# A change to a kernel

A Trainium2 kernel in Tile. Each change is traced through the code before it is run; then its result is given, and at the end why.

## The inputs

The reference program's inputs, by name, type and shape:

~~~text
L0_attn_x: float32 [8, 1024, 256]
L0_attn_W_kv_down: float32 [256, 128]
L0_attn_W_k_up: float32 [128, 256]
L0_attn_W_v_up: float32 [128, 256]
L0_attn_W_q: float32 [256, 256]
L0_attn_W_q_rope: float32 [256, 32]
L0_attn_W_k_rope: float32 [128, 32]
L0_attn_W_o: float32 [256, 256]
L0_ffn_wqkv: float32 [2, 256, 1536]
L0_ffn_q_scale: float32 [2, 64]
L0_ffn_k_scale: float32 [2, 64]
L0_ffn_wo: float32 [2, 512, 256]
L0_ffn_ln_g: float32 [2, 256]
L0_ffn_ln_b: float32 [2, 256]
L0_ffn_w1: float32 [2, 256, 1364]
L0_ffn_b1: float32 [2, 1364]
L0_ffn_w2: float32 [2, 682, 256]
L0_ffn_b2: float32 [2, 256]
~~~

## The kernel

This version passes the check below. Parts that the changes do not touch are left out, as marked.

~~~python
import itertools
import math
from contextlib import ExitStack
import numpy as np
import concourse.bass as bass
import concourse.tile as tile
from concourse import mybir
from concourse._compat import with_exitstack
from concourse.masks import make_identity
F32 = mybir.dt.float32
AF = mybir.ActivationFunctionType
ALU = mybir.AluOpType
AX = mybir.AxisListType
PSUM = bass.MemoryType.PSUM
P = 128
D = 256
T = 1024
NT = T // P
EPS = 1e-5
MASKED = 1e30
TOP = 3e38
NH, HD, DR = 16, 16, 32
NPAIR = NH // 2
KD = HD + DR
# ... lines 25 to 29 left out
DEPTH, HEADS, DH, WINDOW = 2, 8, 64, 128
# ... lines 31 to 34 left out
CH = 512
# ... lines 36 to 38 left out
        self.nc, self.pattern, self.n = nc, pattern, 0
    def __call__(self, out, in_):
        to = self.pattern[self.n % len(self.pattern)]
# ... lines 42 to 74 left out
):
    nc = tc.nc
    B = x.shape[0]
    const = ctx.enter_context(tc.tile_pool(name="const", bufs=1))
    dram = ctx.enter_context(tc.tile_pool(name="dram", bufs=1, space=bass.MemoryType.DRAM))
    ident = const.tile([P, P], F32, name="ident")
    make_identity(nc, ident)
    half = const.tile([P, 16], F32, name="half")
# ... lines 83 to 106 left out
                ps = psum.tile([P, 512], F32, tag="mm", name=f"psn{b}_{g}_{c}")
# ... lines 108 to 110 left out
    def mla(ctx: ExitStack, verdict):
        wp = ctx.enter_context(tc.tile_pool(name="w_mla", bufs=1))
        p1 = ctx.enter_context(tc.tile_pool(name="p1", bufs=1))
# ... lines 114 to 116 left out
        late = ctx.enter_context(tc.tile_pool(name="late", bufs=1))
        small = ctx.enter_context(tc.tile_pool(name="small1", bufs=2))
        pscore = ctx.enter_context(tc.tile_pool(name="pscore", bufs=2, space=PSUM))
        pacc = ctx.enter_context(tc.tile_pool(name="pacc", bufs=1, space=PSUM))
        psum = ctx.enter_context(tc.tile_pool(name="psum1", bufs=2, space=PSUM))
# ... lines 122 to 156 left out
        for dst, src, plain in ((wqr, wqrope, (1, 1, 0, 0)), (wkr, wkrope.unsqueeze(1), (1, 0, 1, 0))):
# ... lines 158 to 177 left out
        vs = []
        for i in range(2):
# ... lines 180 to 182 left out
            vs.append(t)
        ers = [late.tile([P, 1280 + 2048 * c], F32, name=f"er{c}") for c in range(2)]
        most = wp.tile([P, B * 12], F32, name="most")
        least = wp.tile([P, B * 12], F32, name="least")
        class Batch:
# ... lines 188 to 192 left out
            def statistics(self, n, part):
# ... lines 194 to 210 left out
                self.found.append((mv, rstd))
            def normalise(self, n, part):
                mv, rstd = self.found[n]
                if part == 0:
                    if n == 0:
                        self.xn = []
                    self.xn.append(p1.tile([P, 4, D], F32, tag="xn", name=f"xn{self.b}_{n}", bufs=3))
                xn = self.xn[n]
                for i in (2 * part, 2 * part + 1):
                    nc.vector.tensor_scalar(
                        xn[:, i, :], self.x[:, 4 * n + i, :], mv[:, i, 0:1], rstd[:, i : i + 1],
                        ALU.subtract, ALU.mult,
                    )
            def turn(self, n):
                if n == 0:
                    self.xnT = p1.tile([P, 2, T], F32, tag="xnT", name=f"xnT{self.b}")
                for c in range(2):
                    ps = psum.tile([P, 512], F32, tag="mm", name=f"psn{self.b}_{n}_{c}")
# ... lines 229 to 231 left out
            def dense(self, name, ws, rhs, n, c):
                if c == 0:
                    self.sums[name, n] = psum.tile([P, 512], F32, tag="mm", name=f"{name}{self.b}_{n}")
                ps = self.sums[name, n]
                times(ps, ws[c], rhs[c][:, HALF[n]], c == 0, c == len(ws) - 1)
                return self.sums.pop((name, n)) if c == len(ws) - 1 else None
            def down(self, n, c):
                if n == c == 0:
                    self.xnc = [self.xnT[:, 0, :], self.xnT[:, 1, :]]
                    self.ckvT = p1.tile([P, T], F32, tag="ckvT", name=f"ckvT{self.b}")
# ... lines 242 to 244 left out
            def rope_q(self, n, c):
                if n == c == 0:
                    self.rq = p1.tile([P, T], F32, tag="rq", name=f"rq{self.b}")
                ps = self.dense("psrq", [wqr[:, 0, :], wqr[:, 1, :]], self.xnc, n, c)
                if ps is not None:
                    nc.vector.tensor_tensor(self.rq[:, HALF[n]], ps, tab[:, 0, HALF[n]], ALU.mult)
            def rope_k(self, n):
                if n == 0:
                    self.rk = p1.tile([P, T], F32, tag="rk", name=f"rk{self.b}")
                ps = self.dense("psrk", [wkr[:, 0, :]], [self.ckvT], n, 0)
                nc.vector.tensor_tensor(self.rk[:, HALF[n]], ps, tab[:, 1, HALF[n]], ALU.mult)
            def query(self, m, n, c):
                if m == 0 and n == 1 and c == 0:
                    self.q = of[self.b % 2].tile([P, 2, T], F32, tag="q", name=f"q{self.b}")
                ps = self.dense(f"psq{m}_", [wq[:, 0, m, :], wq[:, 1, m, :]], self.xnc, n, c)
                if ps is not None:
                    on_a(self.q[:, m, HALF[n]], ps)
            def keys(self, m, n):
                if n == 0:
                    if m == 0:
                        self.k = []
                    for e in range(2):
                        g = 2 * m + e
                        self.k.append(of[self.b % 2].tile([P, T], F32, tag=f"k{g}", name=f"k{self.b}_{g}"))
                ps = self.dense(f"psk{m}_", [wk[:, m, :]], [self.ckvT], n, 0)
                for e in range(2):
                    nc.scalar.activation(
                        self.k[2 * m + e][:, HALF[n]], ps, AF.Identity, scale=mask[:, e : e + 1]
                    )
            def value(self, g):
                self.v = vs[self.b % 2]
                ps = psum.tile([P, 512], F32, tag="mm", name=f"psv{self.b}_{g}")
# ... lines 277 to 283 left out
            def block(self, c, kb):
                q0 = max(c * 512, kb * P)
                w = (c + 1) * 512 - q0
# ... lines 287 to 291 left out
                return q0, w, ers[c][:, at : at + w]
            def rotary(self, c, kb):
                q0, w, er = self.block(c, kb)
                ps = psum.tile([P, 512], F32, tag="mm", name=f"psR{self.b}_{c}_{kb}")
                times(ps[:, :w], self.rk[:, kb * P : (kb + 1) * P], self.rq[:, q0 : q0 + w], True, True)
                n = 12 * self.b + 8 * (1 - c) + kb
                nc.scalar.activation(er, ps[:, :w], AF.Exp, scale=SCALE, accum_out=most[:, n : n + 1])
                nc.vector.tensor_reduce(least[:, n : n + 1], er, AX.X, ALU.min)
                if q0 == kb * P:
                    nc.gpsimd.affine_select(
                        out=er[:, :P], in_=er[:, :P], pattern=[[1, P]],
                        compare_op=ALU.is_ge, fill=0.0, base=0, channel_multiplier=-1,
                    )
            def start(self):
                b = self.b
                self.onat = late.tile([P, NT, NH, HD], F32, tag="onat", name=f"onat{b}")
                self.rs = small.tile([P, NT, NH], F32, tag="rs", name=f"rs{b}")
                self.acc = {}
            def scores(self, key, parts):
                two = [pscore.tile([P, 2, 512], F32, tag="sc", name=f"sc{self.b}_{key}_{i}") for i in range(2)]
                lo = 0
                for c, g, kb in parts:
                    q0, w, _ = self.block(c, kb)
                    for n in range(4):
                        rows = slice(32 * n, 32 * n + 32)
                        nc.tensor.matmul(
                            two[n // 2][:, n % 2, lo : lo + w], self.k[g][rows, kb * P : (kb + 1) * P],
                            self.q[rows, g // 2, q0 : q0 + w], start=True, stop=True,
                        )
                    lo += w
                pts = []
                for i, sc in enumerate(two):
                    pt = late.tile([P, 2, 512], F32, tag="pt", name=f"pt{self.b}_{key}_{i}", bufs=6)
                    nc.scalar.activation(pt, sc, AF.Exp, scale=SCALE)
                    pts.append(pt)
                return pts
            def turned(self, parts, pts):
# ... lines 329 to 333 left out
                er = er.unsqueeze(1)
                for pt in pts:
                    t = pt.rearrange("p j (s w) -> p (j s) w", w=w)
                    nc.vector.tensor_tensor(t, t, er.to_broadcast([P, 1024 // w, w]), ALU.mult)
            def values(self, parts, pts):
                lo, ended = 0, []
                for c, g, kb in parts:
                    q0, w, _ = self.block(c, kb)
                    if kb == 0:
                        self.acc[g] = pacc.tile([P, 512], F32, tag=f"acc{g % 2}", name=f"acc{self.b}_{c}_{g}")
                    for n in range(4):
                        h = 4 * g + n
                        nc.tensor.matmul(
                            self.acc[g][32 * n : 32 * n + 32, q0 - c * 512 :],
                            self.v[:, kb, h * VW : h * VW + 32], pts[n // 2][:, n % 2, lo : lo + w],
                            start=(kb == 0), stop=(kb == 4 * c + 3),
                        )
                    lo += w
                    if kb == 4 * c + 3:
                        oT = late.tile([P, 512], F32, tag="oaT", name=f"oaT{self.b}_{c}_{g}", bufs=2)
                        on_a(oT, self.acc.pop(g))
                        ended.append((c, g, oT))
                return ended
            def finished(self, c, g, oT):
                ps = psum.tile([P, 4, 4, 32], F32, tag="mm", name=f"pst{self.b}_{c}_{g}")
                for i in range(4):
                    flip(ps[:, i].rearrange("p h d -> p (h d)"), oT[:, i * P : (i + 1) * P])
                r = self.rs[:, 4 * c : 4 * c + 4, 4 * g : 4 * g + 4]
                nc.vector.reciprocal(r, ps[:, :, :, HD])
                nc.vector.tensor_tensor(
                    self.onat[:, 4 * c : 4 * c + 4, 4 * g : 4 * g + 4, :], ps[:, :, :, :HD],
                    r.unsqueeze(3).to_broadcast([P, 4, 4, HD]), ALU.mult,
                )
            def out_turn(self, t):
                if t == 4:
                    self.oTs, self.adds = {}, {}
                elif t == 0:
                    verdict(self.rs.rearrange("p t h -> p (t h)"), f"a{self.b}")
                ps = psum.tile([P, 4, P], F32, tag="mm", name=f"pso{self.b}_{t}")
                for i in range(4):
                    flat = self.onat[:, t + i // 2].rearrange("p h d -> p (h d)")
                    flip(ps[:, i, :], flat[:, (i % 2) * P : (i % 2 + 1) * P])
                self.oTs[t] = late.tile([P, 4, P], F32, tag="oT", name=f"oT{self.b}_{t}", bufs=2)
                on_a(self.oTs[t], ps)
            def out_add(self, t, i):
                if i == 0:
                    self.adds[t] = psum.tile([P, 2, D], F32, tag="mm", name=f"psx{self.b}_{t}")
                ps = self.adds[t]
                for c in range(2):
                    times(ps[:, i], self.oTs[t][:, 2 * i + c, :], wout[:, c, :], c == 0, c == 1)
                if i == 1:
                    del self.oTs[t], self.adds[t]
                    two = slice(t, t + 2)
# ... lines 387 to 389 left out
        def at(step, who, name, *args):
            beside.setdefault(step, []).append((who, name, args))
        for step, who, *what in (
            (0, 1, "load"), (0, 0, "query", 1, 1, 0), (0, 0, "query", 1, 1, 1),
            (1, 0, "value", 2),
            (2, 0, "keys", 1, 0),
            (3, 0, "keys", 1, 1), (3, 1, "statistics", 0, 0),
# ... lines 397 to 404 left out
            (12, 0, "rotary", 0, 2), (12, 1, "turn", 0), (12, 1, "normalise", 1, 0),
# ... lines 406 to 408 left out
            (16, 1, "turn", 1),
# ... lines 410 to 416 left out
            (24, 1, "keys", 0, 0), (24, 1, "value", 0),
            (25, 1, "value", 1),
            (26, 1, "keys", 0, 1),
# ... lines 420 to 428 left out
        ):
            at(step, who, *what)
        batches = [Batch(b) for b in range(B)]
        def do(b, step, only=(-1, 0, 1)):
            for who, name, args in beside.get(step, []):
                if who in only and 0 <= b + who < B:
                    getattr(batches[b + who], name)(*args)
        units = []
        for c in (1, 0):
            for g in (0, 2):
                k0 = 4 * c
                units += [[(c, i, kb)] for kb in range(k0 + 1) for i in (g, g + 1)]
                units.append([(c, g, k0 + 2), (c, g + 1, k0 + 2)])
                units += [[(c, i, k0 + 1), (c, i, k0 + 3)] for i in (g, g + 1)]
        for step in range(len(units)):
            do(-1, step)
        E = mybir.EngineType
        line, done = [], []
        with tc.manual_schedule(engines={E.PE, E.DVE, E.Activation, E.Pool}):
            for b in range(B + 1):
                for step in range(len(units) if b < B else 9):
                    if b < B:
                        if step == 0:
                            batches[b].start()
                        line.append((batches[b], units[step], batches[b].scores(step, units[step])))
                    if len(line) > 1 or b == B:
                        for bt, unit, pts in line[-2 : -1] if b < B else line[-1:] if step == 0 else []:
                            bt.turned(unit, pts)
                    ended = []
                    if len(line) > 2 or b == B and line:
                        bt, unit, pts = line.pop(0)
                        ended = [(bt, e) for e in bt.values(unit, pts)]
                    if done:
                        bt, e = done.pop(0)
                        bt.finished(*e)
                    done += ended
                    do(b, step)
        ok = small.tile([P, 2, B * 12], F32, tag="okr", name="okr", bufs=1)
        nc.vector.tensor_scalar(ok[:, 0, :], most, TURN, None, ALU.is_le)
        nc.vector.tensor_scalar(ok[:, 1, :], least, 1 / TURN, None, ALU.is_ge)
        verdict.add(ok.rearrange("p m n -> p (m n)"), "turn")
    ST = CH // P
    NF = HID // P
    FULL = NF * P
    REST = HID - FULL
    def local(ctx: ExitStack, verdict):
        wa = ctx.enter_context(tc.tile_pool(name="w_att", bufs=1))
        small = ctx.enter_context(tc.tile_pool(name="small3", bufs=4))
        px = ctx.enter_context(tc.tile_pool(name="l_x", bufs=3))
        pxT = ctx.enter_context(tc.tile_pool(name="l_xT", bufs=2))
# ... lines 479 to 485 stand in the diff
        ones = p1.tile([P, 32], F32, name="ones_l")
        nc.gpsimd.memset(ones, 1.0)
        rest_hid = p1.tile([P, CH], F32, name="rest_hid")
        nc.gpsimd.memset(rest_hid, 0.0)
        nc.gpsimd.memset(rest_hid[32:64], 1.0)
        stats = p1.tile([P, 2, B * DEPTH * NT], F32, name="stats")
        xs = [dram.tile([P, NT, D], F32, tag=f"xs{b}", name=f"xs{b}") for b in range(B)]
        ys = [dram.tile([T + 1, D], F32, tag=f"y{i}", name=f"y{i}") for i in range(3)]
        zero = p1.tile([1, P], F32, name="zero")
        nc.gpsimd.memset(zero, 0.0)
        for y in ys:
            nc.sync.dma_start(y[0:1, P:], zero)
        H = DH // 2
        def load_attention(l):
            w = {}
            w["qkv"] = wa.tile([P, 2, 3 * INNER], F32, tag="qkv", name=f"l_qkv{l}")
            nc.sync.dma_start(w["qkv"], wqkv[l].rearrange("(c p) e -> p c e", p=P))
            for name, src in (("cos", xpos_cos), ("sin", xpos_sin)):
                w[name] = wa.tile([P, NT, 2, DH], F32, tag=name, name=f"l_{name}{l}")
                nc.scalar.dma_start(w[name], src)
                f = wa.tile([P, 2, DH], F32, tag=f"f{name}", name=f"l_f{name}{l}")
                for i, sc_ in enumerate((q_scale, k_scale)):
# ... lines 508 to 512 left out
                nc.vector.tensor_tensor(
                    w[name], w[name], f.unsqueeze(1).to_broadcast([P, NT, 2, DH]), ALU.mult
                )
            return w
        def load_o(l):
            w = wa.tile([P, 4, D], F32, tag="o", name=f"l_o{l}")
            for g in range(2):
                for j in range(4):
                    h = 4 * g + j
                    nc.sync.dma_start(
                        w[32 * j : 32 * j + 32, 2 * g : 2 * g + 2],
                        wo[l, h * DH : (h + 1) * DH].rearrange("(a p) e -> p a e", a=2),
# ... lines 525 to 563 left out
        def load_x2(b, n):
            xt = p1.tile([P, ST, D], F32, tag="x2", name=f"x2_{b}_{n}")
# ... lines 566 to 578 left out
        def normalise(t, found):
            mv, rstd = found
            for i in range(ST):
                nc.vector.tensor_scalar(
                    t[:, i, :], t[:, i, :], mv[:, i, 0:1], rstd[:, i : i + 1], ALU.subtract, ALU.mult
                )
        def turn(dst, off, t, key, w=None):
            for c in range(2):
                ps = psum.tile([P, CH], F32, tag="mm", name=f"pst{key}_{c}")
                for i in range(ST):
                    nc.tensor.transpose(ps[:, i * P : (i + 1) * P], t[:, i, c * P : (c + 1) * P], ident)
                if w is None:
                    evac(dst[:, c, off : off + CH], ps)
                else:
                    nc.scalar.activation(
                        dst[:, c, off : off + CH], ps, AF.Identity, scale=w["gain"][:, c : c + 1],
                        bias=w["shift"][:, c : c + 1],
                    )
        def stream(b, l):
            xs_ = px.tile([P, NT, D], F32, tag="xs", name=f"xs{b}_{l}")
            parts = [slice(ST * n, ST * n + ST) for n in range(NCH)]
# ... lines 600 to 611 left out
            for n in range(NCH):
                turn(xT, 1 + n * CH, xs_[:, parts[n]], f"s{b}_{l}_{n}")
                yield xs_, xT
        qT = p1.tile([P, 4, T], F32, name="qT")
# ... lines 616 to 618 left out
        turns = itertools.cycle(pairs)
        class Pass:
            def __init__(self, n, l, b, w, x_, xT):
                self.n, self.l, self.b, self.w, self.x_, self.xT = n, l, b, w, x_, xT
                self.y = ys[n % 3]
                self.hs, self.rot, self.vs, self.kTs, self.pts, self.oTs = {}, {}, {}, {}, {}, {}
            def key(self, i):
                return f"{self.b}_{self.l}_{i}"
            def left(self, i):
                return (self.xT[:, 0, 1 + i * P : 1 + (i + 1) * P], self.xT[:, 1, i * P : (i + 1) * P])
            def qk(self, i):
                key, w = self.key(i), self.w
                A, S = w["cos"], w["sin"]
                qk = next(turns).rearrange("p (n j) (m d) -> p n (j m) d", n=2, d=DH)
                for n in range(2):
                    for c in range(2):
                        nc.tensor.matmul(
                            qk[:, n].rearrange("p h d -> p (h d)"), self.left(i)[c],
                            w["qkv"][:, c, n * INNER : (n + 1) * INNER], start=(c == 0), stop=(c == 1),
                        )
                sq = p1.tile([P, 2, HEADS, DH], F32, tag="sq", name=f"sq{key}")
                nc.scalar.activation(sq, qk, AF.Square)
                t1 = p1.tile([P, 2, HEADS, DH], F32, tag="t1", name=f"t1{key}", bufs=3)
                nc.vector.tensor_tensor(t1, qk, A[:, i].unsqueeze(2).to_broadcast([P, 2, HEADS, DH]), ALU.mult)
                t2 = p1.tile([P, 2, HEADS, DH], F32, tag="t2", name=f"t2{key}")
                for lo, hi in ((0, H), (H, 0)):
                    nc.vector.tensor_tensor(
                        t2[:, :, :, lo : lo + H], qk[:, :, :, hi : hi + H],
                        S[:, i, :, lo : lo + H].unsqueeze(2).to_broadcast([P, 2, HEADS, H]), ALU.mult,
                    )
                ss = small.tile([P, 2, HEADS], F32, tag="ss", name=f"ss{key}")
                nc.vector.tensor_reduce(ss, sq, AX.X, ALU.add)
                nc.vector.tensor_scalar(ss, ss, 1e-24, None, ALU.max)
                rn = small.tile([P, 2, HEADS], F32, tag="rn", name=f"rn{key}")
                rsqrt(rn.rearrange("p i h -> p (i h)"), ss.rearrange("p i h -> p (i h)"), 2 * HEADS)
                nc.gpsimd.tensor_tensor(t1, t1, t2, ALU.add)
                nc.gpsimd.tensor_tensor(t1, t1, rn.unsqueeze(3).to_broadcast([P, 2, HEADS, DH]), ALU.mult)
                self.rot[i] = t1
            def v(self, i):
                key = self.key(i)
                pv = psum.tile([P, INNER], F32, tag="mm", name=f"pv{key}")
                for c in range(2):
                    nc.tensor.matmul(
                        pv, self.left(i)[c], self.w["qkv"][:, c, 2 * INNER :], start=(c == 0), stop=(c == 1)
# ... lines 663 to 727 stand in the diff
                    oTs[i // 2] = p2.tile([P, 4, 2 * P], F32, tag="oT", name=f"oT{key}")
                at = self.n * NT + i
# ... lines 730 to 740 stand in the diff
                two = slice(2 * n, 2 * n + 2)
                ps = psum.tile([P, 2, D], F32, tag="mm", name=f"psw{key}_{n}")
                for i in range(2):
                    for c in range(4):
                        nc.tensor.matmul(
                            ps[:, i, :], oT[:, c, i * P : (i + 1) * P], self.w["o"][:, c, :],
                            start=(c == 0), stop=(c == 3),
                        )
                nc.vector.tensor_tensor(x_[:, two], ps, x_[:, two], ALU.add)
                rows = slice(2 * n * P, (2 * n + 2) * P)
                nc.sync.dma_start(y[rows, :P].rearrange("(t p) d -> p t d", p=P), x_[:, two, :P])
                rows = slice(2 * n * P + 1, (2 * n + 2) * P + 1)
                nc.sync.dma_start(y[rows, P:].rearrange("(t p) d -> p t d", p=P), x_[:, two, P:])
                m, o = divmod(2 * n + 2, ST)
                if o == 0:
                    self.hs[m - 1] = p2.tile([P, ST, D], F32, tag="h", name=f"h{key}_{m - 1}")
                    rows = slice((m - 1) * CH, m * CH)
                    nc.sync.dma_start(self.hs[m - 1], y[rows].rearrange("(t p) d -> p t d", p=P))
        passes = [(l, b) for l in range(DEPTH) for b in range(B)]
        made = {}
        chunks = [(n, m) for n in range(len(passes)) for m in range(NCH)]
        ds, found = {}, {}
        def look_at_chunk(k):
            if k < len(chunks):
                n, m = chunks[k]
                found[k] = statistics(made[n].hs[m], f"h{made[n].key(m)}")
        def norm_chunk(k):
            if k < len(chunks):
                n, m = chunks[k]
                normalise(made[n].hs[m], found.pop(k))
        def turn_chunk(k, w):
            if k < len(chunks):
                n, m = chunks[k]
                ds[k] = p2.tile([P, 2, CH], F32, tag="d", name=f"d{made[n].key(m)}")
                turn(ds[k], 0, made[n].hs.pop(m), f"h{made[n].key(m)}", w)
        def mlp():
# ... lines 777 to 783 left out
            for k, (q, n) in enumerate(chunks):
                l, b, x_ = made[q].l, made[q].b, made[q].x_
                key = made[q].key(n)
                d = ds.pop(k)
                def up(i):
                    ps = psum.tile([P, CH], F32, tag="mm", name=f"ag{key}_{i}")
# ... lines 790 to 792 left out
                hid = p1.tile([P, NF, CH], F32, tag="hid", name=f"hid{key}")
                for i in range(NF):
# ... lines 795 to 798 left out
                    nc.vector.scalar_tensor_tensor(
                        hid[:, i, :], a, w["b1"][:, 2 * i : 2 * i + 1], ge, ALU.add, ALU.mult
# ... lines 801 to 804 left out
                last = slice(2 * NF, 2 * NF + 1)
                nc.scalar.activation(
                    ge[:REST], both[64 : 64 + REST], AF.Gelu, bias=w["b1"][64 : 64 + REST, last]
                )
                nc.vector.scalar_tensor_tensor(
                    rest_hid[:REST], both[:REST], w["b1"][:REST, last], ge[:REST], ALU.add, ALU.mult
# ... lines 811 to 815 left out
                for g in range(ST // 2):
                    two = slice(ST * n + 2 * g, ST * n + 2 * g + 2)
                    ps = psum.tile([P, 2, D], F32, tag="mm", name=f"psy{key}_{g}")
                    for t in range(2):
                        cols = slice((2 * g + t) * P, (2 * g + t + 1) * P)
                        for i in range(NF + 1):
                            left = hid[:, i, cols] if i < NF else rest_hid[:, cols]
                            nc.tensor.matmul(ps[:, t, :], left, w["2"][:, i, :], start=(i == 0), stop=(i == NF))
                    nc.vector.tensor_tensor(x_[:, two], ps, x_[:, two], ALU.add)
                    part = slice(ST * n + 2 * g, ST * n + 2 * g + 2)
                    if l + 1 < DEPTH:
                        nc.sync.dma_start(xs[b][:, part], x_[:, part])
                    else:
                        rows = slice(n * CH + 2 * g * P, n * CH + (2 * g + 2) * P)
                        both = xt[:, 2 * g : 2 * g + 2]
                        nc.vector.tensor_tensor(both, x_[:, part], both, ALU.add)
                        nc.sync.dma_start(out[b, rows].rearrange("(t p) d -> p t d", p=P), both)
                    if g == 0:
                        norm_chunk(k + 1)
                        yield
                    else:
                        if k + 1 < len(chunks) and made[chunks[k + 1][0]].l > l:
                            w = load_mlp(l + 1)
                        turn_chunk(k + 1, w)
                yield
        LAG = 11
        windows = len(passes) * NT
        streams = {}
        def ahead(n):
            if n < len(passes):
                l, b = passes[n]
                if n not in streams:
                    streams[n] = stream(b, l)
                return next(streams[n])
        w = load_attention(0)
        for _ in range(3 + NCH):
            first = ahead(0)
        ready = {0: first}
# ... lines 854 to 864 stand in the diff
                n, i = divmod(step, NT)
                if step < windows and i == 0:
                    l, b = passes[n]
                    if n and b == 0:
                        o = w["o"]
                        w = load_attention(l)
                        w["o"] = o
                    made[n] = Pass(n, l, b, w, *ready.pop(n))
# ... lines 873 to 891 stand in the diff
                    each(step, "v", 0)
                if i >= NT - 5 and step < windows:
                    got = ahead(n + 1)
                    if got:
                        ready[n + 1] = got
            for _ in units:
                pass
        ok = p1.tile([P, 2, B * DEPTH * NT], F32, name="okl")
        for m, top in enumerate((HIGH, 1 / LOW)):
            nc.vector.tensor_scalar(ok[:, m, :], stats[:, m, :], top, None, ALU.is_le)
        verdict.add(ok.rearrange("p m n -> p (m n)"), "local")
    def general_mla(ctx: ExitStack):
        wp = ctx.enter_context(tc.tile_pool(name="w_mla", bufs=1))
        xp = ctx.enter_context(tc.tile_pool(name="x_mla", bufs=2))
        p1 = ctx.enter_context(tc.tile_pool(name="p1", bufs=1))
        p2 = ctx.enter_context(tc.tile_pool(name="p2", bufs=2))
        small = ctx.enter_context(tc.tile_pool(name="small1", bufs=4))
        psum = ctx.enter_context(tc.tile_pool(name="psum1", bufs=3, space=PSUM))
        evac = Evacuate(nc, "va")
        def load_x(b):
            xt = xp.tile([P, NT, D], F32, tag="x", name=f"x{b}")
            for g in range(2):
# ... lines 914 to 930 left out
        with nc.allow_non_contiguous_dma(reason="weights, once"):
            for c in range(2):
                rows = slice(c * P, (c + 1) * P)
                for j in range(2):
                    o = j * 64 + HD
                    nc.sync.dma_start(wqa[:, c, o : o + DR], W_q_rope[rows, :])
                    nc.sync.dma_start(wqb[:, c, o : o + HR], W_q_rope[rows, HR:])
                    nc.sync.dma_start(wqb[:, c, o + HR : o + DR], W_q_rope[rows, :HR])
# ... lines 939 to 962 left out
        nc.gpsimd.affine_select(
            out=mask[:, T - P :], in_=mask[:, T - P :], pattern=[[-1, P]], compare_op=ALU.is_ge,
            fill=MASKED, base=0, channel_multiplier=1,
        )
        def rope(dst, wa, wb, rhs, scale, name):
            k = len(rhs)
            for n in range(2):
                cols = slice(n * 512, (n + 1) * 512)
                parts = []
                for w, tab, s in ((wa, cosT, "a"), (wb, sinT, "b")):
                    ps = psum.tile([P, 512], F32, tag="mm", name=f"ps{name}{s}{n}")
# ... lines 974 to 976 left out
                    nc.vector.scalar_tensor_tensor(r, ps, scale, tab[:, cols], ALU.mult, ALU.mult)
                    parts.append(r)
                nc.gpsimd.tensor_tensor(dst[:, cols], parts[0], parts[1], ALU.add)
        for b in range(B):
            xnT = p2.tile([P, 2, T], F32, tag="xnT", name=f"xnT{b}")
            norm_transposed(xt, xnT, 0, p2, "xn", small, psum, evac, f"a{b}")
            ckvT = p2.tile([P, T], F32, tag="ckvT", name=f"ckvT{b}")
            for n in range(2):
                cols = slice(n * 512, (n + 1) * 512)
                ps = psum.tile([P, 512], F32, tag="mm", name=f"psc{b}_{n}")
                for c in range(2):
                    nc.tensor.matmul(ps, wkvd[:, c, :], xnT[:, c, cols], start=(c == 0), stop=(c == 1))
                evac(ckvT[:, cols], ps)
# ... lines 990 to 995 left out
            for g in range(NT // 2):
                ps = psum.tile([P, 512], F32, tag="mm", name=f"psv{b}_{g}")
# ... lines 998 to 1002 left out
                evac(v[:, 2 * g : 2 * g + 2, :].rearrange("p a d -> p (a d)"), ps)
            nxt = load_x(b + 1) if b + 1 < B else None
            onat = p1.tile([P, NT, D], F32, tag="onat", name=f"onat{b}")
            for pr in range(NPAIR):
                qp = p2.tile([P, T], F32, tag="qp", name=f"qp{b}_{pr}")
                kp = p2.tile([P, T], F32, tag="kp", name=f"kp{b}_{pr}")
                for n in range(2):
                    cols = slice(n * 512, (n + 1) * 512)
                    ps = psum.tile([P, 512], F32, tag="mm", name=f"psk{b}_{pr}_{n}")
                    nc.tensor.matmul(ps, wk[:, pr, :], ckvT[:, cols], start=True, stop=True)
                    nc.vector.tensor_tensor(kp[:, cols], ps, rk[:, cols], ALU.add)
                    ps = psum.tile([P, 512], F32, tag="mm", name=f"psq{b}_{pr}_{n}")
# ... lines 1015 to 1018 left out
                    nc.vector.scalar_tensor_tensor(qp[:, cols], ps, QS, rq[:, cols], ALU.mult, ALU.add)
                acc = psum.tile([P, NT, 2, HD], F32, tag="acc", name=f"acc{b}_{pr}", bufs=1)
                sums = small.tile([P, NT, 2], F32, tag="sums", name=f"sums{b}_{pr}")
                for qt in range(NT):
                    nk = (qt + 1) * P
                    scs = []
                    for j in range(2):
                        rows = slice(64 * j, 64 * j + KD)
                        sc = psum.tile([P, T], F32, tag="big", name=f"sc{b}_{pr}_{qt}_{j}", bufs=2)
                        for k0 in range(0, nk, 512):
                            k1 = min(nk, k0 + 512)
                            nc.tensor.matmul(
                                sc[:, k0:k1], qp[rows, qt * P : nk], kp[rows, k0:k1], start=True, stop=True
                            )
                        scs.append(sc)
                    for j, sc in enumerate(scs):
                        h = 2 * pr + j
                        key = f"{b}_{h}_{qt}"
                        pt = p2.tile([P, T], F32, tag="p", name=f"p{key}", bufs=3)
                        low = small.tile([P, 1], F32, tag="low", name=f"low{key}")
                        nc.vector.tensor_tensor_reduce(
                            out=pt[:, :nk], in0=sc[:, :nk], in1=mask[:, T - nk :], scale=1.0, scalar=TOP,
                            op0=ALU.add, op1=ALU.min, accum_out=low,
                        )
                        nc.scalar.activation(
                            pt[:, :nk], pt[:, :nk], AF.Exp, bias=low, scale=-1.0,
                            accum_out=sums[:, qt, j : j + 1],
                        )
                        for g0 in range(0, qt + 1, 4):
                            g1 = min(qt + 1, g0 + 4)
                            ps = psum.tile([P, 512], F32, tag="mm", name=f"pst{key}_{g0}")
                            for kb in range(g0, g1):
                                nc.tensor.transpose(
                                    ps[:, (kb - g0) * P : (kb - g0 + 1) * P],
                                    pt[:, kb * P : (kb + 1) * P], ident,
                                )
                            pT = p2.tile([P, 512], F32, tag="pT", name=f"pT{key}_{g0}", bufs=4)
                            evac(pT[:, : (g1 - g0) * P], ps[:, : (g1 - g0) * P])
                            for kb in range(g0, g1):
                                nc.tensor.matmul(
                                    acc[:, qt, j, :], pT[:, (kb - g0) * P : (kb - g0 + 1) * P],
                                    v[:, kb, h * HD : (h + 1) * HD], start=(kb == 0), stop=(kb == qt),
                                )
                rs = small.tile([P, NT, 2], F32, tag="rs", name=f"rs{b}_{pr}")
                nc.vector.reciprocal(rs, sums)
                nc.vector.tensor_tensor(
                    onat[:, :, pr * 2 * HD : (pr + 1) * 2 * HD].rearrange("p t (j d) -> p t j d", j=2),
                    acc, rs.unsqueeze(3).to_broadcast([P, NT, 2, HD]), ALU.mult,
                )
            for t in range(NT):
                ps = psum.tile([P, 512], F32, tag="mm", name=f"pso{b}_{t}")
                for c in range(2):
                    nc.tensor.transpose(ps[:, c * P : (c + 1) * P], onat[:, t, c * P : (c + 1) * P], ident)
                oT = p2.tile([P, 2, P], F32, tag="oT", name=f"oT{b}_{t}")
                evac(oT.rearrange("p c t -> p (c t)"), ps[:, :D])
                ps = psum.tile([P, 512], F32, tag="mm", name=f"psx{b}_{t}")
# ... lines 1075 to 1080 left out
    def load_layer(l, wf):
# ... lines 1082 to 1109 left out
        W.append(w)
    def load_tables(wf, tmp):
        raw = {}
        for name, src in (("cos", xpos_cos), ("sin", xpos_sin)):
            raw[name] = tmp.tile([P, NT, 2, DH], F32, name=f"x{name}")
            nc.sync.dma_start(raw[name], src)
        H = DH // 2
        for l in range(DEPTH):
            s = tmp.tile([P, 2, DH], F32, name=f"sc{l}")
            r = tmp.tile([P, 2, DH], F32, name=f"scr{l}")
# ... lines 1120 to 1123 left out
            for name, f in (("cos", s), ("sin", r)):
                W[l][name] = wf.tile([P, NT, 2, DH], F32, name=f"{name}{l}")
                nc.vector.tensor_tensor(
                    W[l][name], raw[name], f.unsqueeze(1).to_broadcast([P, NT, 2, DH]), ALU.mult
                )
    def general_local(ctx: ExitStack):
        p1 = ctx.enter_context(tc.tile_pool(name="f1", bufs=1))
        p2 = ctx.enter_context(tc.tile_pool(name="f2", bufs=2))
        p3 = ctx.enter_context(tc.tile_pool(name="f3", bufs=3))
        small = ctx.enter_context(tc.tile_pool(name="small2", bufs=4))
        psum = ctx.enter_context(tc.tile_pool(name="psum2", bufs=3, space=PSUM))
        evac = Evacuate(nc, "va")
        mask = p1.tile([P, 2, WINDOW], F32, name="mask2")
        nc.gpsimd.memset(mask, 0.0)
        nc.gpsimd.affine_select(
            out=mask[:, 0, :], in_=mask[:, 0, :], pattern=[[1, WINDOW]], compare_op=ALU.is_ge,
            fill=MASKED, base=0, channel_multiplier=-1,
        )
        nc.gpsimd.affine_select(
            out=mask[:, 1, :], in_=mask[:, 1, :], pattern=[[-1, WINDOW]], compare_op=ALU.is_ge,
            fill=MASKED, base=0, channel_multiplier=1,
        )
        ones = p1.tile([P, P], F32, name="ones")
        nc.gpsimd.memset(ones, 1.0)
        mean = p1.tile([P, P], F32, name="mean")
# ... lines 1149 to 1157 left out
        def window(l, b, w, xT, before):
# ... lines 1159 to 1161 left out
            qk = psum.tile([P, 2, HEADS, DH], F32, tag="big", name=f"qk{key}", bufs=2)
# ... lines 1163 to 1168 left out
            pv = psum.tile([P, INNER], F32, tag="mm", name=f"pv{key}")
# ... lines 1170 to 1174 left out
            evac(v, pv)
            qn = p2.tile([P, 2, HEADS, DH], F32, tag="qn", name=f"qn{key}")
# ... lines 1177 to 1182 left out
            nc.vector.tensor_tensor(qn, qk, rn.unsqueeze(3).to_broadcast([P, 2, HEADS, DH]), ALU.mult)
            rot = p2.tile([P, 2, HEADS, DH], F32, tag="rot", name=f"rot{key}")
            nc.gpsimd.tensor_tensor(
                rot, qn, A[:, w].unsqueeze(2).to_broadcast([P, 2, HEADS, DH]), ALU.mult
            )
            t2 = p1.tile([P, 2, HEADS, DH], F32, tag="t2", name=f"t2{key}")
            H = DH // 2
            for lo, hi in ((0, H), (H, 0)):
                nc.vector.tensor_tensor(
                    t2[:, :, :, lo : lo + H], qn[:, :, :, hi : hi + H],
                    S[:, w, :, lo : lo + H].unsqueeze(2).to_broadcast([P, 2, HEADS, H]), ALU.mult,
# ... lines 1194 to 1196 left out
            for i, pool in ((0, p2), (1, p3)):
                ps = psum.tile([P, 4, P], F32, tag="mm", name=f"psq{key}_{i}")
                flat = rot[:, i].rearrange("p h d -> p (h d)")
                for c in range(4):
                    nc.tensor.transpose(ps[:, c, :], flat[:, c * P : (c + 1) * P], ident)
                t = pool.tile([P, 4, P], F32, tag="qT" if i == 0 else "kT", name=f"qkT{key}_{i}")
                evac(t, ps)
                qkT.append(t)
            qT, kT = qkT
            blocks = [(0, *before)] if before else []
            blocks.append((1, kT, v))
            first = blocks[0][0]
            acc = psum.tile([P, HEADS, DH], F32, tag="acc", name=f"acc{key}", bufs=1)
            sums = small.tile([P, HEADS], F32, tag="wsums", name=f"sums{key}")
            for g in range(2):
                sc = psum.tile([P, 4, 2, WINDOW], F32, tag="big", name=f"sc{key}_{g}", bufs=2)
                pt = p2.tile([P, 4, 2, WINDOW], F32, tag="p", name=f"p{key}_{g}")
                for i in range(4):
                    h = 4 * g + i
                    rows = slice(64 * (h % 2), 64 * (h % 2) + DH)
# ... lines 1217 to 1231 left out
                    ps = psum.tile([P, 4, P], F32, tag="mm", name=f"pst{key}_{g}_{i0}")
# ... lines 1233 to 1243 left out
            rs = small.tile([P, HEADS], F32, tag="wrs", name=f"rs{key}")
# ... lines 1245 to 1255 left out
                    ps = psum.tile([P, 4, P], F32, tag="mm", name=f"pso{b}_{l}_{n}_{i}")
# ... lines 1257 to 1261 left out
                    ps = psum.tile([P, CH], F32, tag="mm", name=f"psw{b}_{l}_{n}_{m}")
# ... lines 1263 to 1275 left out
                mu = psum.tile([P, CH], F32, tag="mm", name=f"mu{key}")
# ... lines 1277 to 1283 left out
                var = psum.tile([P, 4], F32, tag="mm", name=f"var{key}")
# ... lines 1285 to 1297 left out
                rb = psum.tile([P, CH], F32, tag="mm", name=f"rb{key}")
# ... lines 1299 to 1320 left out
                    ps = psum.tile([P, CH], F32, tag="mm", name=f"psy{key}_{o}")
# ... lines 1322 to 1338 left out
                ps = psum.tile([P, 2, D], F32, tag="mm", name=f"psf{b}_{g}")
# ... lines 1340 to 1379 left out
    with tc.tile_pool(name="psum_v", bufs=1, space=PSUM) as psum:
        ps = psum.tile([1, 1], F32, name="psbad")
        nc.tensor.matmul(ps, bad, column, start=True, stop=True)
        nc.vector.tensor_copy(count, ps)
    taken = nc.values_load(count[0:1, 0:1], min_val=0, max_val=P)
    with tc.If(taken > 0):
        with ExitStack() as one:
            general_mla(one)
        with ExitStack() as weights:
# ... lines 1389 to 1391 left out
            with tc.tile_pool(name="rawtables", bufs=1) as tmp:
# ... lines 1393 to 1395 left out
def _tables():
# ... lines 1397 to 1405 left out
    turns = np.stack([np.concatenate([one, one, other, other]), np.concatenate([one, other, one, other])], 1)
# ... lines 1407 to 1409 left out
    base = ((i + f(0.4 * DH)) / f(1.4 * DH)).astype(f).astype(np.float64)
    scale = base[None, :] ** ((t.astype(np.float64) - T // 2) / (WINDOW // 2))[:, None]
# ... lines 1412 to 1426 left out
def _build(inputs):
    import concourse.bacc as bacc
    nc = bacc.Bacc("TRN2", target_bir_lowering=False, num_devices=1)
    arrays, args = {}, []
    for name, a in [(n, inputs[n]) for n in _INS] + list(_tables().items()):
        a = np.ascontiguousarray(a)
        arrays[f"in_{name}_dram"] = a
        args.append(
            nc.dram_tensor(f"in_{name}_dram", a.shape, mybir.dt.from_np(a.dtype), kind="ExternalInput").ap()
        )
    shape = arrays["in_L0_attn_x_dram"].shape
    args.append(nc.dram_tensor("out_0_dram", shape, F32, kind="ExternalOutput").ap())
# ... lines 1439 to 1446 left out
~~~

## The check

Each version is built for the chip and then run in the instruction-level simulator with its race detector on. The run must end, and the outputs must be finite and agree with the reference within bounds. A version can fail by a data race, a semaphore race, a deadlock, NaN or inf, wrong values, a read of memory that it has not written, or a refusal by the build. The simulator fills memory that was never written with NaN and refuses most reads of bytes that still belong to an earlier tile. Tile gives a tile its slot at its first write; tiles of one tag take their slots in the order in which the code first writes them, while other ready work may be reordered; a deadlock over slots is found when the kernel is built. The race detector takes semaphore waits and drains, with what follows from them, as order. Queue order serves between TensorE's matmuls and transposes, except in the row-tile case below; on another engine it does not order a compute instruction's write after an earlier compute instruction's read, whatever the distance. It also counts as data races, when nothing orders them, two engines on one PSUM bank and 32-partition quadrant, reads included; two matmuls from different row tiles of one tiling mode into one bank and quadrant; and two Pool instructions in which different Q7 cores both read or both write the same 16 partitions, the cores being counted from each operand's start partition. A wait on an engine's compute instruction covers its earlier compute instructions. Most reads of SBUF or PSUM bytes last written under another tensor's name are refused, padding included.

## Change 1, to the kernel above

~~~diff
--- before.py
+++ after.py
@@ -479,7 +479,7 @@
         p1 = ctx.enter_context(tc.tile_pool(name="l1", bufs=1))
         p2 = ctx.enter_context(tc.tile_pool(name="l2", bufs=2))
         ppair = [ctx.enter_context(tc.tile_pool(name="pair0", bufs=1, space=PSUM))]
-        psum = ctx.enter_context(tc.tile_pool(name="psum3", bufs=3, space=PSUM))
+        psum = ctx.enter_context(tc.tile_pool(name="psum3", bufs=2, space=PSUM))
         ppair.append(ctx.enter_context(tc.tile_pool(name="pair1", bufs=1, space=PSUM)))
         pacc = ctx.enter_context(tc.tile_pool(name="pacc3", bufs=1, space=PSUM))
         evac = Evacuate(nc, "a")
@@ -663,65 +663,77 @@
                     )
                 self.vs[i] = p1.tile([P, INNER], F32, tag="v", name=f"v{key}", bufs=6)
                 evac(self.vs[i], pv)
-            def transposes(self, i):
+            def transposes(self, i, n):
                 key = self.key(i)
-                self.kTs[i] = p1.tile([P, 4, P], F32, tag="kT", name=f"kT{key}", bufs=2)
-                r = self.rot.pop(i)
-                for n, dst in ((0, qT[:, :, i * P : (i + 1) * P]), (1, self.kTs[i])):
-                    ps = psum.tile([P, 4, P], F32, tag="mm", name=f"psq{key}_{n}")
-                    flat = r[:, n].rearrange("p h d -> p (h d)")
-                    for c in range(4):
-                        nc.tensor.transpose(ps[:, c, :], flat[:, c * P : (c + 1) * P], ident)
-                    evac(dst, ps)
-            def scores(self, i):
+                if n == 0:
+                    dst = qT[:, :, i * P : (i + 1) * P]
+                else:
+                    dst = self.kTs[i] = p1.tile([P, 4, P], F32, tag="kT", name=f"kT{key}", bufs=2)
+                ps = psum.tile([P, 4, P], F32, tag="mm", name=f"psq{key}_{n}")
+                flat = self.rot[i][:, n].rearrange("p h d -> p (h d)")
+                for c in range(4):
+                    nc.tensor.transpose(ps[:, c, :], flat[:, c * P : (c + 1) * P], ident)
+                evac(dst, ps)
+                if n == 1:
+                    del self.rot[i]
+            def scores(self, i, g):
                 n = 2 if i + 1 < NT else 1
-                kT = self.kTs.pop(i)
-                self.pts[i] = []
-                for g in range(2):
-                    key = f"{self.key(i)}_{g}"
-                    flat = next(turns)
-                    for c in range(2):
-                        for j in range(2):
-                            rows = slice(64 * j, 64 * j + DH)
-                            for t in range(4):
-                                keys = slice(32 * t, 32 * t + 32)
-                                q0, q1 = 32 * t, min(32 * t + 32 + P, n * P)
+                kT = self.kTs[i]
+                if g == 0:
+                    self.pts[i] = []
+                key = f"{self.key(i)}_{g}"
+                flat = next(turns)
+                for c in range(2):
+                    for j in range(2):
+                        rows = slice(64 * j, 64 * j + DH)
+                        for t in range(4):
+                            keys = slice(32 * t, 32 * t + 32)
+                            q0, q1 = 32 * t, min(32 * t + 32 + P, n * P)
+                            nc.tensor.matmul(
+                                flat[keys, 2 * j + c, q0:q1], kT[rows, 2 * g + c, keys],
+                                qT[rows, 2 * g + c, i * P + q0 : i * P + q1], start=True, stop=True,
+                            )
+                pt = p1.tile([P, 4, 2 * P], F32, tag="pt", name=f"pt{key}", bufs=5)
+                nc.scalar.activation(pt[:, :, : n * P], flat[:, :, : n * P], AF.Exp, scale=-1.0)
+                nc.gpsimd.affine_select(
+                    out=pt[:, :, :P], in_=pt[:, :, :P], pattern=[[0, 4], [1, P]],
+                    compare_op=ALU.is_ge, fill=0.0, base=0, channel_multiplier=-1,
+                )
+                if n == 2:
+                    nc.gpsimd.affine_select(
+                        out=pt[:, :, P:], in_=pt[:, :, P:], pattern=[[0, 4], [-1, P]],
+                        compare_op=ALU.is_ge, fill=0.0, base=0, channel_multiplier=1,
+                    )
+                self.pts[i].append(pt)
+            def values(self, i, turn):
+                vs, pts = self.vs, self.pts
+                if turn == 0:
+                    self.o = pacc.tile([P, 2, 4, P], F32, tag="acc", name=f"o{self.key(i)}")
+                own = [(i, 0, 0, P), (i, 0, P // 2 if i else 0, P)]
+                before = [(i - 1, P, 0, P // 2), (i - 1, P, 0, P)]
+                blocks = [own[:1] + before[:1], before[1:] + own[1:]] if i else [own[:1], own[1:]]
+                last = len(blocks[0]) - 1
+                for a in range(3):
+                    for n in range(last + 1):
+                        for j in range(4):
+                            for half in range(2):
+                                m, off, q0, q1 = blocks[half][n]
+                                g = half ^ turn
+                                h = 4 * g + j
+                                keys = slice(64 * half, 64 * half + 64)
+                                left = vs[m][keys, h * DH + a * 32 :][:, :32] if a < 2 else ones[keys]
                                 nc.tensor.matmul(
-                                    flat[keys, 2 * j + c, q0:q1], kT[rows, 2 * g + c, keys],
-                                    qT[rows, 2 * g + c, i * P + q0 : i * P + q1], start=True, stop=True,
+                                    self.o[32 * j : 32 * j + 32, g, a, q0:q1], left,
+                                    pts[m][g][keys, 2 * (j % 2) + j // 2, off + q0 : off + q1],
+                                    start=(turn == a == n == 0), stop=(turn == 1 and a == 2 and n == last),
                                 )
-                    pt = p1.tile([P, 4, 2 * P], F32, tag="pt", name=f"pt{key}", bufs=5)
-                    nc.scalar.activation(pt[:, :, : n * P], flat[:, :, : n * P], AF.Exp, scale=-1.0)
-                    nc.gpsimd.affine_select(
-                        out=pt[:, :, :P], in_=pt[:, :, :P], pattern=[[0, 4], [1, P]],
-                        compare_op=ALU.is_ge, fill=0.0, base=0, channel_multiplier=-1,
-                    )
-                    if n == 2:
-                        nc.gpsimd.affine_select(
-                            out=pt[:, :, P:], in_=pt[:, :, P:], pattern=[[0, 4], [-1, P]],
-                            compare_op=ALU.is_ge, fill=0.0, base=0, channel_multiplier=1,
-                        )
-                    self.pts[i].append(pt)
-            def values(self, i):
-                key, vs, pts, oTs = self.key(i), self.vs, self.pts, self.oTs
-                blocks = [(i - 1, P)] if i else []
-                blocks.append((i, 0))
-                o = pacc.tile([P, 2, 2, P], F32, tag="acc", name=f"o{key}")
-                s = psum.tile([P, 2, P], F32, tag="mm", name=f"s{key}")
-                for g in range(2):
-                    for a in range(3):
-                        for m, off in blocks:
-                            for j in range(4):
-                                h = 4 * g + j
-                                rows = slice(32 * j, 32 * j + 32)
-                                if a < 2:
-                                    left = vs[m][:, h * DH + a * 32 : h * DH + a * 32 + 32]
-                                nc.tensor.matmul(
-                                    o[rows, g, a, :] if a < 2 else s[rows, g, :],
-                                    left if a < 2 else ones,
-                                    pts[m][g][:, 2 * (j % 2) + j // 2, off : off + P],
-                                    start=(m == blocks[0][0]), stop=(m == i),
-                                )
+                if turn == 1:
+                    self.divide(i)
+                    if i:
+                        del vs[i - 1], pts[i - 1]
+            def divide(self, i):
+                key, oTs, o = self.key(i), self.oTs, self.o
+                s = o[:, :, 2, :]
                 rs = p2.tile([P, 2, P], F32, tag="lrs", name=f"rs{key}")
                 nc.vector.reciprocal(rs, s)
                 if i % 2 == 0:
@@ -730,11 +742,9 @@
                 nc.vector.tensor_reduce(stats[:, 1, at : at + 1], s, AX.XY, ALU.add)
                 nc.vector.tensor_tensor(
                     oTs[i // 2][:, :, (i % 2) * P : (i % 2 + 1) * P].rearrange("p (g a) q -> p g a q", g=2),
-                    o, rs.unsqueeze(2).to_broadcast([P, 2, 2, P]), ALU.mult,
+                    o[:, :, :2, :], rs.unsqueeze(2).to_broadcast([P, 2, 2, P]), ALU.mult,
                 )
                 nc.vector.tensor_reduce(stats[:, 0, at : at + 1], rs, AX.XY, ALU.add)
-                if i:
-                    del vs[i - 1], pts[i - 1]
             def output(self, n):
                 oT = self.oTs.pop(n)
                 x_, y, key = self.x_, self.y, f"{self.b}_{self.l}"
@@ -854,11 +864,11 @@
         w["o"] = load_o(0)
         units = mlp()
         next(units)
-        def each(step, name, back):
+        def each(step, name, back, *args):
             j = step - back
             if 0 <= j < windows:
                 n, i = divmod(j, NT)
-                getattr(made[n], name)(i)
+                getattr(made[n], name)(i, *args)
         E = mybir.EngineType
         with tc.manual_schedule(engines={E.PE, E.DVE, E.Activation, E.Pool}):
             for step in range(windows + LAG):
@@ -873,19 +883,24 @@
                 late = step < windows and n and i == 0 and b == 0
                 if not late:
                     each(step, "qk", 0)
-                each(step, "transposes", 2)
+                each(step, "values", 4, 0)
+                each(step, "scores", 3, 0)
+                each(step, "transposes", 2, 0)
                 if not late:
                     each(step, "v", 0)
                 if step >= LAG:
                     next(units, None)
-                each(step, "values", 4)
-                each(step, "scores", 3)
+                each(step, "transposes", 2, 1)
+                if windows + 2 <= step < windows + 4:
+                    next(units, None)
+                each(step, "values", 4, 1)
+                each(step, "scores", 3, 1)
                 j = step - 6
                 if 0 <= j < windows and j % 2 == 0:
                     made[j // NT].output(j % NT // 2)
                 elif 0 <= j < windows - 1 and (j + 1) % (B * NT) == 0:
                     w["o"] = load_o(passes[(j + 1) // NT][0])
-                if step >= LAG - 2:
+                if LAG - 2 <= step and not windows + 2 <= step < windows + 4:
                     next(units, None)
                 if late:
                     each(step, "qk", 0)
~~~

### Trace

1. Hunks in order.
- `psum3` (tag "mm") goes from 3 to 2 bufs.
- `transposes(i, n)` and `scores(i, g)` are split into one call per part; the bodies are otherwise the same (tags "kT" bufs 2, "pt" bufs 5, "mm", `turns`).
- `values(i, turn)` is rewritten: `self.o` is `[P, 2, 4, P]` in "acc", the sums go to `a == 2`, contraction is over 64-key halves, and start/stop flags are new. The "mm" tile `s` is removed.
- `divide` reads `o[:, :, 2, :]` and `o[:, :, :2, :]`; the `del` moves to `values`.
- `each` takes arguments. The step order changes, and one `next(units)` is relocated for two steps.

2. PSUM space. `o` holds 2·4·128·4 = 4096 B, two banks, with g selecting the bank. `flat` is indexed `[keys, 4, 256]`, 4096 B, so each pair takes 2 banks. Before: 2+3+2+1 = 8. After: 2+2+2+2 = 8. It fits.

3. Row tiles in `values`. Half 0 uses partitions 0..63, half 1 uses 64..127: two row tiles. Within a turn, `g = half ^ turn` puts them in different banks. Turn 0 has rows 0..63 into bank 0 and rows 64..127 into bank 1. Turn 1 swaps them. Do turn 0's writes to bank 0 (row tile 0) race with turn 1's writes to bank 0 (row tile 64), same quadrant j, same 64×32 mode? The Trainium skill, "PSUM — Partial Sum Buffer", states that different row tiles may not access one bank at once and that software must synchronise them. Queue order is excluded by the check here, so a semaphore chain is needed.

4. Chain between the turns. PE is under `manual_schedule`, so its order is: values turn 0, scores g=0, transposes n=0, `v`, an mlp unit, transposes n=1, values turn 1. With two "mm" slots, `psq_0` is the first tile after turn 0 and `pv` the second. The third "mm" tile (an mlp tile or `psq_1`) reuses the slot of `psq_0`. Its first PE write waits for `evac(dst, ps)`, which waited on the transposes of `psq_0`. A wait on those covers earlier PE instructions, turn 0 included. Turn 1 follows that wait on PE, so it is ordered. An "mm" tile held across an mlp yield would only bring the reuse earlier.

5. Boundary steps, with W = `windows`. Values run at steps 4..W+3.
- Steps 4..W-1, not late: `psq_0`, `pv`, `psq_1` give the three tiles.
- Late step (n = B, i = 0, step 8B): `v` is skipped, and the mlp unit at `step >= LAG` fills in. If it makes two or more "mm" tiles, or one plus `psq_1`, the third tile reuses the slot. This needs 8B ≥ 11.
- Steps W, W+1: `psq_0`, mlp unit, `psq_1`.
- Steps W+2, W+3: no transposes, and two mlp units lie between the turns, through the added `if windows + 2 <= step < windows + 4: next(units, None)`. Three "mm" tiles, or a PE wait on `hid` made from an `up` result issued after turn 0, closes it. Some yields of `mlp` are in lines left out. The printed tail has `psy` for g=0, a yield, then `psy` for g=1 and two `turn` tiles.

Turn 1 of window i against turn 0 of window i+1: the new "acc" tile (bufs 1) waits for `divide`'s vector reads, which waited on turn 1's matmuls.

6. Start flags. `start=(turn == a == n == 0)` fires once per (j, half) in turn 0, covering each bank × quadrant j once. The bits of the whole bank are cleared, so the first writes to a=1 and a=2 overwrite. For i>0, bank 0 starts with `own[0]` on columns 0..127. Bank 1 starts with `before[1]` on 0..127. The n=1 blocks (0..63 and 64..127) then add. For a=1,2 the n=0 block again covers all 128 columns first. Turn 1 adds everywhere. For i=0, `own[1]` has q0 = 0, so both are full width. No second start clears a live group. `stop` maps to `last_mm`, which the same page says has no effect on hardware.

7. Coverage of keys. Half 0 takes own keys 0..63 over queries 0..127 and previous keys 0..63 over queries 0..63. The mask `[-1, P]` with multiplier 1 keeps key ≥ query, so queries 64..127 are zero for those keys. Half 1 takes previous keys 64..127 over all queries and own keys 64..127 over queries 64..127; the first mask keeps query ≥ key, so queries below 64 are zero. Over both turns each g gets both halves: g=0 gets half 0 then half 1, g=1 the reverse. The sums equal the old ones. Reads are subsets of `pt` regions written by the activation: `off + q1` ≤ 256, and window i-1 ≤ 6 has n = 2. `left` is `[64, 32]`, starting at the same partition as the moving operand; `ones[keys]` is memset over all 128 partitions. Columns of `vs` end at 7·64+32+32 = 512.

8. Tag "pt", 5 slots. At step s turn 0 already needs both g, so all of `pts[s-4]` (written at step s-1) and `pts[s-5]` are read in both turns. Scores g=0 of s-3 adds a fifth tile before turn 1. Its slot belonged to g=1 of s-6, last read in step s-1. Scores g=1 needs the slot of g=0 of s-5, freed by turn 1, which precedes it on PE. Five suffice with no cycle.

9. Other tags.
- Scores of window s-3 read qT for windows s-3 and s-2. The latter is written by `transposes(…, 0)` at step s, which now comes after `scores 3, 0`.
- Check: `transposes` with back 2 at step s handles window s-2, and scores with back 3 handles s-3, reading `qT[..., i*P+q0 : i*P+q1]` with q1 up to 32·3+160 = 256. Even t=0 reaches q1 = 160, into window i+1 = s-2.
- In the old order `each(step, "transposes", 2)` came before `each(step, "scores", 3)`. In the new order `each(step, "scores", 3, 0)` comes before `each(step, "transposes", 2, 0)`.
- At step 3, scores(0, 0) reads `qT[:, 0:2, 128:256]`, while step 2 wrote only columns 0..127. Window 1's q is written later in step 3. `qT` is `p1.tile(name="qT")`, with no earlier write in the printed lines; lines 616 to 618 are left out.

10. Consequence. In the first pass those columns were never written under the name qT. The pools of `mla` came earlier, so the bytes hold another tile's data and the read is refused, or they are fresh and hold the NaN fill. Later passes would read the previous pass's queries. Tile adds a write-after-read wait, so it is no race. Only g=0 is hit; g=1 comes after the transpose.

11. Remaining. "kT": `kTs[s-3]` is live until scores g=1, and `kTs[s-2]` takes the other slot, so 2 suffice. "v": windows s-5..s are six tiles, against bufs 6. Two "mm" slots could deadlock only if the unseen mlp lines hold more than two tiles at once.

12. Weighing. The certain fault is the read of `qT` columns 128..255 at step 3 before their first write, on every schedule, ahead of any values call. Possible faults (a slot deadlock, the row-tile chain at the tail) rest on unseen lines. The forecast is a refused read of memory not written under that tile.

Verdict before the run: it reads memory that it has not written, or goes out of bounds (chance of passing: 4 in 100).

### Result

The version read memory that it had not written, or went out of bounds.

~~~text
RuntimeError: Attempt to read data for sbuf tensor qT_8361 (id: 905) accessed memory that's potentially conflicting with
  - x6_5354 (line 126, id: 593)
~~~

## Trying a fix

Steps 9 and 10 found this fault: the refused tensor qT_8361 is their `qT`, and x6_5354 is the earlier owner of the unwritten bytes. A repair must put window s-2's query transposes before `scores` part 0; kept after `values` turn 0, they also leave step 4's chain as it is.

~~~diff
--- before.py
+++ after.py
@@ -885,6 +885,6 @@
                     each(step, "qk", 0)
                 each(step, "values", 4, 0)
+                each(step, "transposes", 2, 0)
                 each(step, "scores", 3, 0)
-                each(step, "transposes", 2, 0)
                 if not late:
                     each(step, "v", 0)
~~~

At step 3 columns 128..255 of `qT` are now written before `scores` part 0 reads them. Tile counts stay the same, and "pt" still needs five slots. Where those scores read the fresh columns, their wait on `evac` also orders turn 1 after turn 0, the late step included. The remaining risk is the tail or two "mm" slots in the left-out mlp lines; a pass is likely. Chance of passing: 84 in 100.

The patched version passed the check.

The run confirms that the swap cures the fault: `transposes` part 0 writes window s-2's queries before `scores` part 0 reads them, with values turn 0 still ahead of both. The tail and the two "mm" slots, a risk the forecast laid to left-out `mlp` lines, passed too. It gives up issuing those scores ahead of the transposes; by the code they could also stand after `transposes` part 1 (not run). The patched version was not run on a chip.

## Why change 1 failed

For most reads, a tile's bytes must be written under its own name before they are read; the check's text gives the rule. Tile tracks the accesses in the order in which the code makes them, so a read placed ahead of its write gets no wait for it. The kernel before the change had the same reach into the next window, protected by `each(step, "transposes", 2)` standing before `each(step, "scores", 3)`.

By the code a chip would be harmed too (not run): heads 0..3 would score against leftover bytes in the first pass and the previous pass's queries afterwards.

The trace in hindsight. The forecast before the run was right. Steps 9 and 10 decided it, and the message bears out step 10's case of another tile's data. Step 9's values of `q1`, 256 at most and 160 at t = 0, recount correctly, as do the 8 banks, 5 "pt" slots and 6 "v" slots.

Steps 5 and 11 rested on left-out `mlp` yields and on B; step 9 on left-out lines after `qT`, which the message shows do not write those bytes. Step 11's "only if" is too narrow: two "mm" tiles held across an `mlp` yield would already leave no slot for the next `psq` tile. Step 1 is loose in two places, without effect here: the `del` stood in `values` before the change too, and `scores` no longer pops `kTs`. The patched version keeps two "mm" slots, the new `values` and the tail's two units between the turns, and neither possible second fault appears in it. Its `scores` part 0 adds a wait on `evac` between the turns wherever it reads the next window, so the slot chain of step 4 was not tested by itself on those steps.

To carry over. When calls in a software-pipelined step are split or reordered, check each read of bytes that another call writes (here the next window's, `q1` beyond `P`), and confirm that the write it needs still comes first in the code.
